# A change to a kernel

A Trainium2 kernel in raw Bass. Each change is traced through the code before it is run; then its result is given, and at the end why.

## The inputs

From the reference program:

~~~python
kernel_name = 'mk_gnn_preln_d4_gnn_r32_db1a64'
~~~

The reference program's inputs, by name, type and shape:

~~~text
x: float32 [3125, 256]
src: int32 [53125]
dst: int32 [53125]
edge_attr_3: float32 [53125, 3]
edge_type_3: int32 [53125]
edge_weight: float32 [53125]
node_type_4: int32 [3125]
L0_gnn_W: float32 [256, 256]
L0_gnn_b: float32 [256]
L0_gnn_W1: float32 [256, 256]
L0_gnn_b1: float32 [256]
L0_gnn_W2: float32 [256, 256]
L0_gnn_b2: float32 [256]
L1_gnn_W: float32 [256, 256]
L1_gnn_b: float32 [256]
L2_gnn_W_Q: float32 [3, 4, 8, 32, 32]
L2_gnn_W_K: float32 [3, 4, 8, 32, 32]
L2_gnn_W_V: float32 [3, 4, 8, 32, 32]
L2_gnn_W_E: float32 [3, 3, 8, 32, 32]
L2_gnn_mu: float32 [3, 8, 3]
L2_gnn_Wo: float32 [3, 256, 256]
L2_gnn_bo: float32 [3, 256]
L2_gnn_ln1_g: float32 [3, 256]
L2_gnn_ln1_b: float32 [3, 256]
L2_gnn_ln2_g: float32 [3, 256]
L2_gnn_ln2_b: float32 [3, 256]
L2_gnn_w1: float32 [3, 256, 1024]
L2_gnn_b1: float32 [3, 1024]
L2_gnn_w2: float32 [3, 1024, 256]
L2_gnn_b2: float32 [3, 256]
L2_gnn_out_g: float32 [256]
L2_gnn_out_b: float32 [256]
L3_gnn_W: float32 [256, 256]
L3_gnn_a_src: float32 [8, 32]
L3_gnn_a_dst: float32 [8, 32]
L3_gnn_edge_W: float32 [256, 3]
L3_gnn_edge_b: float32 [256]
L3_gnn_bias: float32 [256]
~~~

## The kernel

This version passes the check below. Parts that the changes do not touch are left out, as marked.

~~~python
import concourse.bass as bass
from concourse import mybir
from contextlib import ExitStack
F32 = mybir.dt.float32
I32 = mybir.dt.int32
U8 = mybir.dt.uint8
ALU = mybir.AluOpType
ACT = mybir.ActivationFunctionType
AX = mybir.AxisListType
P = 128
N = 3125
NB = 25
# ... lines 13 to 112 left out
def load_edges(nc, c, a):
    with Stage(nc, "edges") as st:
# ... lines 115 to 125 left out
        cleared, landed, packed, counted, summed, stored = (
            st.sem(x) for x in ("cleared", "landed", "packed", "counted", "summed", "stored"))
# ... lines 128 to 134 left out
        def _(sp):
            sp.wait_ge(cleared, 1)
            for to, source, w_of in ((ints[0], a["src"], 1), (ints[1], a["dst"], 1), (ints[2], a["edge_type_3"], 1),
# ... lines 138 to 142 left out
                sp.dma_start(to[0:cut, :], rows[0:cut, :]).then_inc(landed, 16)
                sp.dma_start(to[cut:whole, :], rows[cut:whole, :]).then_inc(landed, 16)
                sp.dma_start(to[whole:whole + 1, 0:(E - whole * T) * w_of], rest).then_inc(landed, 16)
# ... lines 146 to 158 left out
        def _(dve):
# ... lines 160 to 171 left out
            dve.wait_ge(landed, 15 * 16)
# ... lines 173 to 242 left out
def fetch_pairs(nc, eng, engine, c, landed, lots):
    K = 8
    for i in range(K * lots.start, K * lots.stop, K):
# ... lines 246 to 248 left out
        for k in range(K):
            j = i + k
            eng.dma_start(c.raw[j % CH:j % CH + 1, j // CH, :, :].rearrange("p e f -> p (e f)"),
                          c.edge_rows[bass.ds(starts[k], PAIR), :].rearrange("(a e) f -> a (e f)", a=1)
                          ).then_inc(landed, 16)
def source_degrees(nc, c):
# ... lines 255 to 258 left out
    with Stage(nc, "degrees") as st:
# ... lines 260 to 275 left out
        landed, act_landed, pool_landed, laid, scaled = (
            st.sem(x) for x in ("landed", "act_landed", "pool_landed", "laid", "scaled"))
        block = st.block()
        @block.sync
        def _(sp):
            sp.wait_ge(tables_ready, 1)
            fetch_pairs(nc, sp, mybir.EngineType.SP, c, landed, BY_SP)
            sp.wait_ge(landed, 16 * 8 * len(BY_SP))
# ... lines 284 to 572 left out
def linear(nc, c, name, source, weights, columns, finish, after=None):
# ... lines 574 to 635 left out
        before = [st.ps(f"before{s}", [P, chunks, P]) for s in range(2)]
# ... lines 637 to 699 left out
def spread_sum(nc, c, name):
    ring, hots, wides = 4, 3, 8
    with Stage(nc, name) as st:
        rows = [st.sb(f"rows{s}", [P, 4, D]) for s in range(ring)]
# ... lines 704 to 725 left out
        def _(pool):
# ... lines 727 to 730 left out
            for n in range(quads):
                pool.wait_ge(row_ready, n + 1)
                for u in range(4):
# ... lines 734 to 736 left out
                    pool.indirect_dma_start(c.sum_rows[u],
                                            bass.IndirectOffsetOnAxis(ap=row_of[:, 4 * n + u:4 * n + u + 1], axis=0),
                                            rows[n % ring][:, u, :], None, compute_op=ALU.add).then_inc(added[u], 16)
# ... lines 740 to 815 left out
        def _(act):
            def deliver(n):
                for i in range(2):
                    act.wait_ge(message_ready, 2 * n + i + 1)
                    for k in range(2):
                        wait(act, added[2 * i + k], 16 * (n - ring + 1))
                    act.activation(rows[n % ring][:, 2 * i:2 * i + 2, :], message[n % 2][:, 2 * i:2 * i + 2, :], ACT.Copy
# ... lines 823 to 870 left out
def between_sums(nc, c, name, bias, w1, b1, w2, b2, w):
    CN = NB // U
# ... lines 873 to 884 left out
    with Stage(nc, name) as st:
# ... lines 886 to 894 left out
        before = [st.ps(f"before{s}", [P, 512]) for s in range(2)]
        product = [st.ps(f"product{s}", [P, 512]) for s in range(2)]
        landed = [st.sem(f"landed{g}") for g in range(CN)]
# ... lines 898 to 907 left out
        def _(sp):
            for g in range(CN):
                for k in range(KT):
                    sp.dma_start(parts[k][:, own(g), :],
                                 c.sum_rows[k][g * U * P:(g + 1) * U * P, :].rearrange("(b p) d -> p b d", p=P)
                                 ).then_inc(landed[g], 16)
# ... lines 914 to 918 left out
        def _(dve):
# ... lines 920 to 929 left out
            def add_tables(g):
                dve.wait_ge(landed[g], 16 * KT)
# ... lines 932 to 1072 left out
def gather_sum(nc, c, name, table, target, encode, offset):
    ring, hots_held, held = 8, 3, 3
    with Stage(nc, name) as st:
        rows = [st.sb(f"rows{s}", [P, 4, D]) for s in range(ring)]
        hot = [st.sb(f"hot{s}", [P, 4, P]) for s in range(hots_held)]
        sums = [st.ps(f"sums{s}", [P, 512]) for s in range(held)]
# ... lines 1079 to 1083 left out
        landed = [st.sem(f"landed{s}") for s in range(ring)]
# ... lines 1085 to 1089 left out
        def _(pool):
            for n in range(NT // 4):
                wait(pool, sums_ready, 2 * (n - ring + 1))
                for u in range(4):
                    t = 4 * n + u
                    pool.indirect_dma_start(rows[n % ring][:, u, :], None, table,
                                            bass.IndirectOffsetOnAxis(ap=c.index[:, t:t + 1], axis=0)
                                            ).then_inc(landed[n % ring], 16)
            for s in range(ring):
                pool.wait_ge(landed[s], 64 * len(range(s, NT // 4, ring)))
        @block.vector
        def _(dve):
# ... lines 1102 to 1105 left out
            def add(j, b):
# ... lines 1107 to 1112 left out
                dve.tensor_tensor(to, to, sums[j % held][:, 0:D], ALU.add).then_inc(added, 1)
            def shift(j):
                wait(dve, coded, j + 1)
                if j % 2 == 0 and j >= 4:
                    wait(dve, code_stored[j // 2 % 2], 16 * (j // 4))
                dve.scalar_tensor_tensor(code[j // 2 % 2][:, j % 2 * 2:j % 2 * 2 + 2, :], code_ps[j % 2][:, :, :],
                                         0.0, spread(offset, 1, 2), ALU.max, ALU.add).then_inc(code_ready, 1)
            for n in range(hots_held):
                mark(n)
            dve.tensor_tensor(place[:, :], c.ident[:, 0:FT], c.ident[:, FT:2 * FT], ALU.add).then_inc(spread_out, 1)
            dve.wait_ge(spread_out, 1)
            dve.tensor_tensor(place[:, :], place[:, :], c.ident[:, 2 * FT:3 * FT], ALU.add).then_inc(spread_out, 1)
            dve.wait_ge(spread_out, 2)
            dve.tensor_tensor(place[:, :], place[:, :], c.ident[:, 3 * FT:4 * FT], ALU.add).then_inc(spread_out, 1)
            dve.wait_ge(spread_out, 3)
            dve.tensor_tensor(wide[:, :, :], spread(encode, 1, FT), spread(place[:, :], 2, D), ALU.mult
                              ).then_inc(spread_out, 1)
            dve.memset(target[:, :, :], 0.0).then_inc(cleared, 1)
            for n in range(NT // 4):
                if n % 4 == 0:
                    blocks = load_blocks(nc, mybir.EngineType.DVE, c, 2 * n, 8)
                shift(2 * n)
                add(2 * n, blocks[2 * n % 8])
                shift(2 * n + 1)
                add(2 * n + 1, blocks[2 * n % 8 + 1])
                if n + hots_held < NT // 4:
                    mark(n + hots_held)
        @block.tensor
        def _(pe):
            def encoded(j):
                if j < NT // 2:
                    g = 2 * j // FT
                    wait(pe, fields_landed[g % 2], 64 * (g // 2 + 1))
                    wait(pe, code_ready, j - 1)
                    pe.matmul(code_ps[j % 2][:, :, :].rearrange("p k d -> p (k d)"), fields[g % 2][:, :],
                              wide[:, 2 * j % FT:2 * j % FT + 2, :].rearrange("p t d -> p (t d)"), start=True, stop=True
                              ).then_inc(coded, 1)
            def total(j):
                n = j // 2
                wait(pe, hot_ready, n + 1)
                wait(pe, landed[n % ring], 64 * (n // ring + 1))
                wait(pe, added, j - held + 1)
                for k in range(2):
                    u = j % 2 * 2 + k
                    last = pe.matmul(sums[j % held][:, 0:D], hot[n % hots_held][:, u, :], rows[n % ring][:, u, :],
                                     start=k == 0, stop=k == 1)
                last.then_inc(sums_ready, 1)
            pe.wait_ge(spread_out, 4)
            encoded(0)
            for n in range(NT // 4):
                encoded(2 * n + 1)
                total(2 * n)
                encoded(2 * n + 2)
                total(2 * n + 1)
        @block.sync
        def _(sp):
            def load_fields(g):
                own = slice(g * FT, min((g + 1) * FT, NT))
                if g * FT < NT:
                    wait(sp, coded, (g - 1) * FT // 2)
                    for f in range(4):
                        sp.dma_start(fields[g % 2][f * FT:f * FT + own.stop - own.start, :], c.field_rows[f, own, :]
                                     ).then_inc(fields_landed[g % 2], 16)
            load_fields(0)
            load_fields(1)
            for n in range(NT // 4):
                sp.wait_ge(code_ready, 2 * n + 2)
                sp.dma_start(c.code_rows[:, 4 * n:4 * n + 4, :], code[n % 2][:, :, :]).then_inc(code_stored[n % 2], 16)
                if n % (FT // 4) == FT // 4 - 1:
                    load_fields(n // (FT // 4) + 2)
            for s in range(2):
                sp.wait_ge(code_stored[s], 16 * (NT // 8))
def fetch(nc, name, copies):
    with Stage(nc, name) as st:
        landed = st.sem("landed")
        block = st.block()
        @block.sync
        def _(sp):
            for to, source in copies:
                sp.dma_start(to, source).then_inc(landed, 16)
# ... lines 1193 to 1199 stand in the diff
        turn8 = [st.sb(f"turn8_{k}", [P, WT * P], U8) for k in range(2)]
        hot8 = [st.sb(f"hot8_{k}", [P, WT * P], U8) for k in range(2)]
        pens = [st.sb(f"pens{k}", [P, 4, P]) for k in range(2)]
        first_hot = [st.sb(f"first_hot{k}", [H, P]) for k in range(2)]
        turned = [st.sb(f"turned{k}", [P, 4, P]) for k in range(2)]
        hot = [st.sb(f"hot{k}", [P, 4, P]) for k in range(2)]
        weighted = st.sb("weighted", [P, WT, VC])
        prods = [st.sb(f"prods{k}", [P, 4, D]) for k in range(2)]
        score = st.sb("score", [P, WT, H])
        climb, most, raised, zz = (st.sb(x, [P, P]) for x in ("climb", "most", "raised", "zz"))
        ends = st.sb("ends", [P, WT, 2])
        up = [st.sb(f"up{k}", [H, 2 * WT]) for k in range(2)]
        tops = st.sb("tops", [H, 2 * WT])
        gap, fall, diag = st.sb("gap", [H, 1]), st.sb("fall", [H, 1]), st.sb("diag", [H, H])
        pick, other = st.sb("pick", [P, 2, WT]), st.sb("other", [P, 2])
        query = [st.ps(f"query{k}", [P, 4, D]) for k in range(2)]
        sums = [st.ps(f"sums{k}", [P, VC]) for k in range(held)]
        small = st.ps("small", [P, 512])
        flat_ps, below_ps = small[:, 0:P], small[:, P:2 * P]
        seq_ps = small[0:H, 2 * P:2 * P + 2 * WT]
        tops_ps = small[:, 2 * P + 32:2 * P + 32 + 2 * WT]
        shrink_ps = small[:, 2 * P + 64:2 * P + 64 + H]
        if not typed:
            code = [st.sb(f"code{k}", [P, 4, D]) for k in range(codes)]
            code_landed = [st.sem(f"code_landed{k}") for k in range(codes)]
            summed, joined = st.sem("summed"), st.sem("joined")
        landed = [st.sem(f"landed{s}") for s in range(ring)]
        turn_landed, hot_landed, pens_landed = (
            [st.sem(f"{x}_landed{k}") for k in range(2)] for x in ("turn", "hot", "pens"))
        (turned_ready, hot_ready, query_ready, multiplied, score_ready, flat_ready, scanned, ends_ready, seq_ready,
         chained, gap_ready, fall_ready, tops_ready, picked, reached, zz_ready, diag_ready, below_ready, shrink_ready,
         prob_ready, weighted_ready, sums_ready, added, rescaled) = (
            st.sem(x) for x in (
                "turned_ready", "hot_ready", "query_ready", "multiplied", "score_ready", "flat_ready", "scanned",
                "ends_ready", "seq_ready", "chained", "gap_ready", "fall_ready", "tops_ready", "picked", "reached",
                "zz_ready", "diag_ready", "below_ready", "shrink_ready", "prob_ready", "weighted_ready", "sums_ready",
                "added", "rescaled"))
        block = st.block()
        def heads(ap):
            return ap.rearrange("p (h d) -> p h d", h=H)
        @block.gpsimd
        def _(pool):
            for n in range(WG * WQ):
# ... lines 1243 to 1248 stand in the diff
            for s in range(ring):
                pool.wait_ge(landed[s], 64 * len(range(s, WG * WQ, ring)))
        @block.sync
        def _(sp):
            def load_turn(n):
                wait(sp, turned_ready, (n - 1) * WQ)
                sp.dma_start(turn8[n % 2][:, :], c.turned_rows[:, n * WT * P:(n + 1) * WT * P]
                             ).then_inc(turn_landed[n % 2], 16)
            def load_hot(n):
                wait(sp, hot_ready, (n - 1) * WQ)
                sp.dma_start(hot8[n % 2][:, :], c.hot_rows[:, n * WT * P:(n + 1) * WT * P]
                             ).then_inc(hot_landed[n % 2], 16)
            def load_pens(n):
                wait(sp, zz_ready, n - 1)
                wait(sp, shrink_ready, n - 2)
                own = c.mask_rows[n * WT:(n + 1) * WT, 0:4 * P]
                sp.dma_start(pens[n % 2][:, :, :].rearrange("p k e -> p (k e)"), spread(own, 1, H)
                             ).then_inc(pens_landed[n % 2], 16)
                sp.dma_start(first_hot[n % 2][:, :], c.mask_rows[n * WT:n * WT + 1, 4 * P:5 * P].broadcast_to([H, P])
                             ).then_inc(pens_landed[n % 2], 16)
            def load_codes(n):
                if not typed:
                    for q in range(n * WQ, (n + 1) * WQ):
                        wait(sp, multiplied, q - codes + 1)
                        sp.dma_start(code[q % codes][:, :, :], c.code_rows[:, 4 * q:4 * q + 4, :]
                                     ).then_inc(code_landed[q % codes], 16)
            load_turn(0)
            for n in range(WG):
                load_codes(n)
                if n + 1 < WG:
                    load_turn(n + 1)
                load_pens(n)
                load_hot(n)
        @block.vector
        def _(dve):
            def product(n, q):
                quad = n * WQ + q
                wait(dve, query_ready, quad + 1)
                if typed:
                    wait(dve, landed[quad % ring], 64 * (quad // ring + 1))
                    other = rows[quad % ring][:, :, 0:D]
                else:
                    wait(dve, code_landed[quad % codes], 16 * (quad // codes + 1))
                    other = code[quad % codes][:, :, :]
                dve.tensor_tensor(prods[q % 2][:, :, :], query[q % 2][:, :, :], other, ALU.mult).then_inc(multiplied, 1)
            def reduce(n, q):
                quad = n * WQ + q
                wait(dve, multiplied, quad + 1)
                own = score[:, 4 * q:4 * q + 4, :]
                last = dve.tensor_reduce(own.rearrange("p k h -> p (k h)"),
                                         prods[q % 2][:, :, :].rearrange("p k (h d) -> p (k h) d", h=H), AX.X, ALU.add)
                if typed:
                    if q == WQ - 1:
                        last.then_inc(score_ready, 1)
                else:
                    last.then_inc(summed, 1)
            def join(n, q):
                if not typed:
                    quad = n * WQ + q
                    own = score[:, 4 * q:4 * q + 4, :]
                    wait(dve, landed[quad % ring], 64 * (quad // ring + 1))
                    wait(dve, summed, quad + 1)
                    dve.tensor_tensor(own, own, rows[quad % ring][:, :, D:D + H], ALU.add).then_inc(joined, 1)
                    if q == WQ - 1:
                        wait(dve, joined, quad + 1)
                        flat = score[:, :, :].rearrange("p u h -> p (u h)")
                        dve.scalar_tensor_tensor(flat, flat, 0.2, flat, ALU.mult, ALU.max).then_inc(score_ready, 1)
            def add(m, j, b):
                wait(dve, sums_ready, m * WP + j + 1)
                wait(dve, added, m * WP + j)
                if j == 0:
                    wait(dve, rescaled, m)
                dve.tensor_tensor(at(c.acc, b), at(c.acc, b), sums[(m * WP + j) % held][:, :], ALU.add
                                  ).then_inc(added, 1)
            def scan_up(m):
                wait(dve, flat_ready, m + 1)
                wait(dve, pens_landed[m % 2], 32 * (m // 2 + 1))
                dve.tensor_tensor_scan(climb[:, :], pens[m % 2][:, 0, :], flat_ps, -FAR, ALU.add, ALU.max
                                       ).then_inc(scanned, 1)
            def scan_down(m):
# ... lines 1329 to 1375 left out
            def weigh(m, q):
                quad = m * WQ + q
                wait(dve, prob_ready, m + 1)
                dve.tensor_tensor(
                    weighted[:, 4 * q:4 * q + 4, :].rearrange("p k (h d) -> p k h d", h=H)[:, :, :, 0:HD],
                    rows[quad % ring][:, :, values:values + D].rearrange("p k (h d) -> p k h d", h=H),
# ... lines 1382 to 1502 left out
        def _(pe):
# ... lines 1504 to 1511 left out
            def total(m, j):
                if m >= 0:
# ... lines 1514 to 1516 left out
                    wait(pe, added, m * WP + j - held + 1)
                    for k in range(2):
                        last = pe.matmul(sums[(m * WP + j) % held][:, :], hot[quad % 2][:, j % 2 * 2 + k, :],
# ... lines 1520 to 1615 left out
def opening(nc, c, a, bias):
    CN = NB // U
    kinds, types = a["L2_gnn_W_E"].shape[1], a["L2_gnn_W_Q"].shape[1]
    parts, lots, ring = 2 + kinds, (range(0, 3), range(3, 6), range(6, H)), 6
    with Stage(nc, "open") as st:
# ... lines 1621 to 1632 left out
        draft = [st.ps(f"draft{s}", [P, 512]) for s in range(ring)]
# ... lines 1634 to 1701 left out
        def _(dve):
# ... lines 1703 to 1738 left out
            def take_values(t):
                wait(dve, stored[t % 2], t // 2 * (16 * puts))
                dve.wait_ge(parked[t // U], 16)
                for k, lot in enumerate(lots):
                    d, n, r = 3 * t + k, len(lot), slice(lot.start * HD, lot.stop * HD)
                    dve.wait_ge(draft_ready, d + 1)
                    x = draft[d % ring][:, 0:n * parts * HD].rearrange("p (h x) -> p h x", h=n)
# ... lines 1746 to 1789 left out
        def _(act):
# ... lines 1791 to 1808 left out
            def take_keys(t, k):
# ... lines 1810 to 1812 left out
                x = draft[d % ring][:, 0:n * parts * HD].rearrange("p (h y e) -> p y h e", h=n, y=parts)
# ... lines 1814 to 1838 left out
        def _(pe):
# ... lines 1840 to 1849 left out
            def work(i):
# ... lines 1851 to 1853 left out
                for h in range(4 * (i % 2), 4 * (i % 2) + 4):
                    k = h // 3
                    d = 3 * t + k
                    if h == lots[k].start:
                        wait(pe, rows_ready, d - ring + 1)
                    last = pe.matmul(draft[d % ring][:, (h - 3 * k) * parts * HD:(h - 3 * k + 1) * parts * HD],
# ... lines 1860 to 1878 left out
def dense(nc, c, a, l, mask):
    CN = NB // U
# ... lines 1881 to 1908 left out
        before = [st.ps(f"before{s}", [P, 4, P]) for s in range(2)]
# ... lines 1910 to 2242 left out
def closing(nc, c, a, l):
    CN, W = NB // U, D + H
# ... lines 2245 to 2273 left out
        before = [st.ps(f"before{s}", [P, 4, P]) for s in range(2)]
# ... lines 2275 to 2687 left out
~~~

## The check

Each version is built for the chip and then run in the instruction-level simulator with its race detector on. The run must end, and the outputs must be finite and agree with the reference within bounds. A version can fail by a data race, a semaphore race, a deadlock, NaN or inf, wrong values, a read of memory that it has not written, or a refusal by the build. The simulator fills memory that was never written with NaN and refuses most reads of bytes that still belong to an earlier tile. The race detector takes semaphore waits and drains, with what follows from them, as order. Queue order serves between TensorE's matmuls and transposes, except in the row-tile case below; on another engine it does not order a compute instruction's write after an earlier compute instruction's read, whatever the distance. It also counts as data races, when nothing orders them, two engines on one PSUM bank and 32-partition quadrant, reads included; two matmuls from different row tiles of one tiling mode into one bank and quadrant; and two Pool instructions in which different Q7 cores both read or both write the same 16 partitions, the cores being counted from each operand's start partition. A wait on an engine's compute instruction covers its earlier compute instructions. Most reads of SBUF or PSUM bytes last written under another tensor's name are refused, padding included.

## Change 1, to the kernel above

~~~diff
--- before.py
+++ after.py
@@ -1193,7 +1193,7 @@
             sp.wait_ge(landed, 16 * len(copies))
 def attend(nc, c, name, table, width, values, typed, spare=()):
     index_of = c.typed_index if typed else c.index[:, :]
-    held, codes = 3, 4
+    held, codes, flying = 3, 4, 3
     with Stage(nc, name) as st:
         ring = RQ if typed else 11
         rows = list(spare) + [st.sb(f"rows{s}", [P, 4, width])[:, :, :] for s in range(ring - len(spare))]
@@ -1243,6 +1243,9 @@
                 wait(pool, weighted_ready, n - ring + 1)
                 for u in range(4):
                     t = n * 4 + u
+                    if t >= flying:
+                        far = (t - flying) // 4
+                        pool.wait_ge(landed[far % ring], 64 * (far // ring) + 16 * ((t - flying) % 4 + 1))
                     pool.indirect_dma_start(rows[n % ring][:, u, :], None, table,
                                             bass.IndirectOffsetOnAxis(ap=index_of[:, t:t + 1], axis=0)
                                             ).then_inc(landed[n % ring], 16)
~~~

### Trace

1. The diff, hunk by hunk.
   - Hunk 1 adds the constant `flying = 3` beside `held, codes = 3, 4`. No buffer, bank or shape changes.
   - Hunk 2 adds, in the Pool loop of `attend`, a `wait_ge` on `landed[far % ring]` before each gather with `t >= 3`. It touches only the `landed` semaphores. The gather's destination, table, index and increment are as before.

2. Targets. Gather t belongs to quad n = t // 4 and adds 16 to `landed[n % ring]`. For gather t - 3, `far = (t - 3) // 4` is its quad, `far % ring` its semaphore, `far // ring` the completed laps at 64 each, and `16 * ((t - 3) % 4 + 1)` counts increments through that gather in its quad. With ring 11:
   - t=3: far 0, `landed[0]` >= 16.
   - t=4: `landed[0]` >= 32.
   - t=5: `landed[0]` >= 48.
   - t=6: `landed[0]` >= 64.
   - t=7: far 1, `landed[1]` >= 16.
   - t=47: far 11, `landed[0]` >= 80.
   
   The index arithmetic is consistent with the final drain, `64 * len(range(s, WG * WQ, ring))`.

3. Can the new wait hang? At t=3 three gathers are already issued, giving up to 48 on `landed[0]` against 16. At t=4 four are issued, 64 against 32. At t=6 the needed 64 comes from gathers 0 to 3, all issued. At t=47 gathers 44, 45 and 46 supply up to 112 against 80. Each wait names an increment issued earlier on the same queue, and it depends on no other engine. The last trip likewise refers to t - 3. The hang suspicion closes here.

4. Can the throttle disturb the ring? `wait(pool, weighted_ready, n - ring + 1)` still precedes the four gathers of a quad, and the new waits only delay issue. The row slots, including `spare`, keep their writers and readers. `product` in the typed case and `join` in the untyped case still wait for `64 * (quad // ring + 1)`, the full count. No new memory access arises, so data order is no weaker than before.

5. Which increments can satisfy the wait at t=3? The Pool has issued gather 0 into `rows[0][:, 0, :]`, gather 1 into `rows[0][:, 1, :]` and gather 2 into `rows[0][:, 2, :]`, each with `.then_inc(landed[n % ring], 16)`, all on `landed[0]`. No earlier wait separates them, since `t >= flying` is false for t = 0, 1, 2. Does the queue make gather 0 finish first? The Trainium skill's DMA page says that nothing orders DMAs across the 16 engines, and that two in flight sharing one semaphore can fill a count meant for the first. Thus 16 can be made up of gather 1's increment, gather 2's, or engine-wise shares of several. The value 16 does not identify gather 0.

6. Does this ambiguity stop after the start? At t=4, gathers 1, 2 and 3 may be in flight and the wait is for 32, so it can again be met by different ones. At t=5 the wait for 48 has the same trouble. At t=6 the value 64 needs all four increments on `landed[0]`, because gathers 4 and 5 increment `landed[1]`, so that wait is exact. At t=7, gathers 4, 5 and 6 all increment `landed[1]` and the threshold is 16, so the ambiguity returns. It recurs in three of every four gathers.

7. Do laps hide it? At t=47 the base 64 is settled: quad 11 begins only after `weighted_ready` reaches 1, which follows use of quad 0 after its full landing wait. Above that base, 80 can still come from gather 44, 45 or 46. The original waits at multiples of 64 had exactly four gathers per lap and were met by one set of increments only. The new intermediate thresholds do not have that property.

8. Weighing. Numerically the waits only pace the Pool, so wrong data, NaN and deadlock are not expected. The check however counts as a semaphore race a wait which different increments can meet. The structure that creates it is present on every schedule, first at t=3 with `landed[0]` >= 16 and three unordered gathers outstanding. No printed line orders those gathers. The forecast is a semaphore race on `landed[0]` in the first `attend` stage.

Verdict before the run: it fails with a semaphore race (chance of passing: 9 in 100).

### Result

The version failed with a semaphore race.

~~~text
SemaphoreRace: Pool (I-26430) waits for semaphore $253 L2a0_landed0 >= 16, which can be met by Pool (I-26421) (incremented it to 16) and also by Pool (I-26427) (incremented it to 48): on hardware the wait may pass after either.
~~~

## Trying a fix

Steps 5 and 6 found this fault: Pool I-26430 is the wait at t=3 for `L2a0_landed0` >= 16, with three unordered gathers outstanding. The increments to 16 (I-26421) and 48 (I-26427) can both meet it. A wait must count every increment already issued on its semaphore.

~~~diff
--- before.py
+++ after.py
@@ -1244,7 +1244,7 @@
                 for u in range(4):
                     t = n * 4 + u
-                    if t >= flying:
+                    if t >= flying and u >= flying - 1:
                         far = (t - flying) // 4
-                        pool.wait_ge(landed[far % ring], 64 * (far // ring) + 16 * ((t - flying) % 4 + 1))
+                        pool.wait_ge(landed[far % ring], 64 * (far // ring) + 16 * min(4, t - 4 * far))
                     pool.indirect_dma_start(rows[n % ring][:, u, :], None, table,
                                             bass.IndirectOffsetOnAxis(ap=index_of[:, t:t + 1], axis=0)
~~~

At u=3 the wait counts all three gathers issued in its quad, 48 above the lap's base; at u=2 it counts all four of the previous quad, 64. Later increments follow the wait on the Pool queue. Gathers at u=0 and u=1 need no wait: at most three stay in flight. Every counted gather is already issued, so no deadlock arises, and no semaphore or byte is added. A hidden second fault remains a small risk. Chance of passing: 93 in 100.

The patched version passed the check.

The run confirms that the patch cures the ambiguous wait (not run on a chip); neither edited line was tested alone. At `u == 3` all three earlier gathers of the quad must land, although the pacing needs just the first, so overlap is given up. The try's "must count every increment already issued" is too strict: an uncounted increment is also safe when it is ordered after the counted ones.

## Why change 1 failed

The deciding rule is the check's: increments that nothing orders must not be able to meet one wait in each other's place. An uncounted increment is safe if it is ordered after the wait or after the counted increments. Before the change, the printed waits on `landed` asked for whole laps, and `weighted_ready` held back the next lap's gathers.

On a chip the early pass would loosen only the pacing: the printed readers of `rows` wait for the full 64 per lap, and slot reuse still waits on `weighted_ready`. So only the checker objects, as far as the printed lines show (not run).

The trace in hindsight. Step 5 decided it, and the message names the wait and the semaphore slot that it gave. Recounting steps 2, 3, 6 and 7 gives the same values, including 112 available against 80 at t = 47 and an exact 64 at t = 6; the patched version keeps that exact wait and passes. Step 7's claim that `weighted_ready` "follows use of quad 0" rests partly on left-out lines, since that semaphore's increment is not printed. Step 8's "first `attend` stage" is also unprinted; the message confirms only the stage name L2a0. The result settles that the shared Pool queue does not order these gathers' increments on `landed[0]` for this wait in the checker; the failing run did not report the later part-count waits.

To carry over. When a change waits for a count on a semaphore that several outstanding DMAs share, check that the threshold requires every increment on it that is ordered neither after the wait nor after the increments it counts; a part count of unordered DMAs does not identify the oldest one.
